# A change to a kernel

A Trainium2 kernel in raw Bass. Each change is traced through the code before it is run; then its result is given, and at the end why.

## The inputs

The reference program's inputs, by name, type and shape:

~~~text
L0_attn_a_x: float32 [1, 2048, 128]
L0_attn_a_Wq: float32 [128, 128]
L0_attn_a_Wk: float32 [128, 128]
L0_attn_a_Wv: float32 [128, 128]
L0_attn_a_Wbeta: float32 [128, 16]
L0_attn_a_Wg: float32 [128, 128]
L0_attn_a_Wout: float32 [128, 128]
L0_attn_a_ln_g: float32 [128]
L0_attn_a_ln_b: float32 [128]
L0_attn_b_W_qkv: float32 [384, 128]
L0_attn_b_proj: float32 [16, 8, 128]
L0_attn_b_W_out: float32 [128, 128]
L0_attn_b_b_out: float32 [128]
L0_ffn_w_g: float32 [128, 8]
L0_ffn_c_fc: float32 [8, 128, 512]
L0_ffn_c_proj: float32 [8, 512, 128]
~~~

## The kernel

This version passes the check below. Parts that the changes do not touch are left out, as marked.

~~~python
from contextlib import ExitStack
import concourse.bass as bass
from concourse import mybir
F32 = mybir.dt.float32
F32R = mybir.dt.float32r
BF16 = mybir.dt.bfloat16
I32 = mybir.dt.int32
ALU = mybir.AluOpType
ACT = mybir.ActivationFunctionType
AX_X = mybir.AxisListType.X
P = 128
TOK = 2048
D = 128
NT = TOK // P
H = 16
HD = D // H
EPS = 1e-5
BK = 512
NB = TOK // BK
# ... lines 20 to 25 stand in the diff
CAP = 640
NS = CAP // P
HALF = CAP // 2
# ... lines 29 to 33 left out
GH = H // NG
# ... lines 35 to 47 left out
def program(nc, x, Wq, Wk, Wv, Wbeta, Wg, Wout, ln_g, ln_b, W_qkv, proj, W_out, b_out, w_g, c_fc, c_proj, out):
# ... lines 49 to 51 left out
    def sem(name):
        return ctx.enter_context(nc.semaphore(name))
    with ctx:
        ps = ctx.enter_context(nc.psum_tensor("ps", [P, 8, BK], F32))
        xres = sb("xres", [P, NT, D])
        xn = sb("xn", [P, NT, D])
        xnT = sb("xnT", [P, TOK])
        ident = sb("ident", [P, P])
# ... lines 60 to 67 left out
        eps_col = sb("eps_col", [P, 1])
# ... lines 69 to 99 left out
        with ExitStack() as a:
            wall = sb("wall", [P, QKVB], F32, a)
# ... lines 102 to 107 left out
            headsum = sb("headsum", [P, 2, 32], F32, a)
            head_of = sb("head_of", [P, H], F32, a)
            beta = sb("beta", [P, TOK], F32, a)
            gate = sb("gate", [P, TOK], F32, a)
            squares = sb("squares", [P, 2, BK], F32, a)
            raw = sb("raw", [P, 2, BK], F32, a)
            norm = sb("norm", [P, TB, 2 * H], F32, a)
            rnorm = sb("rnorm", [P, TB, 2 * H], F32, a)
            rwide = sb("rwide", [P, 2, TB, D], F32, a)
            kT = sb("kT", [P, 2, BK], F32, a)
            vhi = sb("vhi", [P, 2, BK], F32R, a)
            vlo = sb("vlo", [P, 2, BK], F32R, a)
            sel_f = sb("sel_f", [P, HD, P], F32, a)
            sel = sb("sel", [P, HD, P], F32R, a)
            qT = sb("qT", [P, 2, BK], F32, a)
            bkT = sb("bkT", [P, 2, BK], F32, a)
            decay = sb("decay", [P, HD, BK], F32, a)
            state = sb("state", [P, HD, BK], F32, a)
# ... lines 126 to 129 left out
        with ExitStack() as mb:
# ... lines 131 to 150 left out
            expo = sb("expo", [P, 3, 2 * BK], F32, b)
            feat = sb("feat", [P, 4, 2 * BK], F32, b)
            kv_sb = sb("kv_sb", [P, 2, 2 * F], F32, b)
            at_sb = sb("at_sb", [P, 2, 2, BK], F32, b)
# ... lines 155 to 157 left out
            attT = sb("attT", [P, BK], F32, b)
# ... lines 159 to 167 left out
        const_made = sem("const_made")
        slots_clear, y_clear = sem("slots_clear"), sem("y_clear")
        ln_stat, ln_mv, ln_std, ln_rstd, ln_shift, ln_out, xn_turned, xnT_ready = (
            [a_, a_, b_, b_, b_] for a_, b_ in ((sem(f"{name}_a"), sem(f"{name}_b")) for name in
            ("ln_stat", "ln_mv", "ln_std", "ln_rstd", "ln_shift", "ln_out", "xn_turned", "xnT_ready")))
        wT_mm, wT_ready, wbeta_ready = sem("wT_mm"), sem("wT_ready"), sem("wbeta_ready")
        qk_mm, v_mm, beta_mm, gate_mm, sq_ready, raw_ready, sumsq_mm = (
            sem(n) for n in ("qk_mm", "v_mm", "beta_mm", "gate_mm", "sq_ready", "raw_ready", "sumsq_mm"))
        norm_ready, rn_clamped, rn_ready, wide_ready, rep_mm = (
            sem(n) for n in ("norm_ready", "rn_clamped", "rn_ready", "wide_ready", "rep_mm"))
        k_ready, q_ready, bk_ready, vhi_ready, vlo_ready, beta_ready, beta_put, gate_ready = (
            sem(n) for n in ("k_ready", "q_ready", "bk_ready", "vhi_ready", "vlo_ready", "beta_ready", "beta_put",
# ... lines 180 to 187 stand in the diff
        xres_a = sem("xres_a")
        logit_mm, logit_used, route_step = (sem(n) for n in ("logit_mm", "logit_used", "route_step"))
        chosen_ready, rank_mm, rank_used, index_ready, first_put = (
# ... lines 191 to 199 left out
        last_in = [[sem(f"last_in{n}_{c}") for c in range(NB)] for n in range(2)]
# ... lines 201 to 212 left out
            sem(n) for n in ("kv_copied", "kv_turned", "kvl_ready", "at_mm", "at_ready"))
        at_turned, den_ready, rden_ready, att_ready, att_turned, attT_ready, o2_mm, xres_b = (
            sem(n) for n in ("at_turned", "den_ready", "rden_ready", "att_ready", "att_turned",
# ... lines 216 to 226 stand in the diff
        blocks_past = lambda n: NB * (0, 1, 0, 1, 2)[n]
        shifts_past = lambda n: NB * (n == 4)
        row_parts = lambda s: ((0, 2), (2, NS)) if s % NE < NE - 1 else tuple((i, i + 1) for i in range(NS))
# ... lines 230 to 233 left out
        pair_of = lambda n: slice(2 * ((NK + n) % 3), 2 * ((NK + n) % 3) + 2)
# ... lines 235 to 246 left out
        def _(sp):
# ... lines 248 to 257 left out
            def spread(rows, c, i):
                return rows[c].rearrange("(h i) t -> h i t", i=HD)[:, i, :].unsqueeze(1).broadcast_to((H, HD, BK))
            def clear_slots(k, e):
                sp.dma_start(slots_x[k][e * CAP:(e + 1) * CAP, :].rearrange("(p s) d -> p (s d)", s=NS),
                             flat(empty_rows[:])).then_inc(slots_clear, 16)
            def clear_y(k, j):
                sp.dma_start(chosen_rows(k, j), empty_rows[:, 0:TB, 0:D]).then_inc(y_clear, 16)
            sp.wait_ge(zeroed, 1)
            for c in range(NB):
# ... lines 267 to 273 stand in the diff
                    if 1 <= c < 3:
                        clear_slots(c - 1, i)
# ... lines 276 to 279 left out
            def experts(k):
# ... lines 281 to 292 left out
                for e in range(NE):
# ... lines 294 to 304 left out
                    sp.dma_start(flat(xe[:, b, :, :]),
# ... lines 306 to 321 left out
            def stack(c, n):
                for g in range(NG):
                    for r, half in enumerate((0, 1, 0)):
                        sp.dma_start(stk[GR * r:GR * (r + 1), c, g, :].bitcast(F32),
                                     part[GR * g:GR * (g + 1), n, half, c * BK:(c + 1) * BK].bitcast(F32)
# ... lines 327 to 340 left out
            sp.wait_ge(stored, 16 * NB)
        @block.gpsimd
# ... lines 343 to 379 stand in the diff
                pool.memset(low_first[:, :, e], float(NE - e))
            pool.memset(later_tile[:, :, 0:1], 0.0)
            pool.memset(ones_bf[:], 1.0)
            pool.memset(minus_one[:], -1.0)
            pool.iota(rows_x[:, :, D].bitcast(I32).rearrange("p (c s) -> p c s", s=TB), [[BK, KT // TB], [1, TB]], base=0,
                      channel_multiplier=TB).then_inc(ids_made, 1)
            pool.memset(empty_rows[:, :, 0:D], 0.0)
            pool.memset(empty_rows[:, :, D + 1:ROW], 0.0)
# ... lines 388 to 395 stand in the diff
                c, i = divmod(n, HD)
                if i == 0:
                    pool.wait_ge(q_ready, c + 1)
                pool.wait_ge(scan_done, n + 1)
                if c:
                    pool.wait_ge(out_ready, (c - 1) * 2 + i // 4 + 1)
                pool.tensor_tensor(read[:, i, :], state[:, i, :], qT[:, c % 2, :], ALU.mult).then_inc(read_ready, 1)
            def scatter(k, c, n):
# ... lines 404 to 408 left out
                    pool.wait_ge(second_put[(c - 1) % 2], 16 * TB * (k * NB // 2 + (c + 1) // 2))
                pool.indirect_dma_start(
# ... lines 411 to 423 stand in the diff
                        pool.wait_ge(ids_made, 1)
                        pool.wait_ge(slots_clear, 16 * NE * 2)
                    for j in ((0,), (1,), (2,), (3,), (4, 5), (6, 7))[i - 2]:
                        scatter(0, c - 2, j)
            read_product(NSTEP - 1)
# ... lines 429 to 468 left out
            def inverse_root(c):
                tt = slice(TB * c, TB * c + TB)
                pool.wait_ge(ln_mv[4], tiles_past(4) + TB * (c + 1))
                link_root(pool.tensor_scalar(var_eps[:], mv[:, tt, 1], EPS, None, ALU.add))
                link_root(pool.tensor_scalar(guess[:].bitcast(I32), var_eps[:].bitcast(I32), -0.5, float(0x5F3759DF),
                                             ALU.mult, ALU.add))
                link_root(pool.tensor_scalar(half[:], var_eps[:], 0.5, None, ALU.mult))
                y = guess[:]
                for it in range(3):
                    new = rstd[:, tt] if it == 2 else guess[:]
                    link_root(pool.tensor_tensor(y_sq[:], y, y, ALU.mult))
                    link_root(pool.tensor_tensor(y_sq[:], y_sq[:], half[:], ALU.mult))
                    link_root(pool.tensor_scalar(y_sq[:], y_sq[:], -1.0, 1.5, ALU.mult, ALU.add))
                    link_root(pool.tensor_tensor(new, y_sq[:], y, ALU.mult))
                link_root(pool.tensor_scalar(half[:], mv[:, tt, 0], -1.0, None, ALU.mult))
                pool.tensor_tensor(shift[:, tt], half[:], rstd[:, tt], ALU.mult).then_inc(root_ready, 1)
            experts(0)
            pool.wait_ge(w_in, 16 * 6)
            for t in range(NT):
                pool.wait_ge(ln_out[3], NT + t + 1)
# ... lines 489 to 495 left out
        def _(act):
            copy = lambda o, i: act.activation(o, i, ACT.Copy)
            for n, w in enumerate((Wq, Wk, Wv)):
                act.dma_start(wall[:, n * D:(n + 1) * D], w).then_inc(wall_in, 16)
            act.dma_start(wall[:, 3 * D:QKVB], Wbeta).then_inc(wall_in, 16)
            def turned_x(c, bank):
# ... lines 502 to 522 stand in the diff
                         rnorm[:, :, n * H:(n + 1) * H].unsqueeze(3).broadcast_to((P, TB, H, HD))).then_inc(wide_ready, 1)
            def open_beta(c, bank):
                act.wait_ge(beta_mm, c + 1)
                act.activation(beta[:, block_of(c)], ps[:, bank, :], ACT.Sigmoid).then_inc(beta_ready, 1)
            def open_gate(c, bank):
# ... lines 528 to 534 stand in the diff
                act.wait_ge(vlo_ready, c + 1)
                copy(ps[:, 2, :], beta[:, block_of(c)]).then_inc(beta_put, 1)
            def copy_oT(c):
                act.wait_ge(out_ready, 2 * c + 2)
                copy(oT[:], ps[:, 6, :]).then_inc(oT_ready, 1)
            def normalise_o(c):
                act.wait_ge(ln_shift[1], c + 1)
                for t in range(TB):
                    tt = slice(TB * c + t, TB * c + t + 1)
# ... lines 544 to 550 left out
            def ln_root(n, c, moments=None):
                act.wait_ge(ln_mv[n], tiles_past(n) + TB * (c + 1))
                var = mv[:, TB * c:TB * c + TB, 1] if moments is None else moments[:, :, 1]
                act.activation(std[:, TB * c:TB * c + TB], var, ACT.Sqrt, bias=eps_col[:]).then_inc(ln_std[n], 1)
            def ln_rows(n, c):
# ... lines 556 to 563 left out
                for t in range(TB * c, TB * c + TB):
                    act.activation(rows_x[:, t, 0:D], xres[:, t, :], ACT.Identity, scale=rstd[:, t:t + 1],
                                   bias=shift[:, t:t + 1]).then_inc(ln_out[n], 1)
            def second_rows(n, c):
                act.wait_ge(ln_out[n], tiles_past(n) + TB * (c + 1))
                copy(rows_x[:, NT + TB * c:NT + TB * c + TB, 0:D],
                     rows_x[:, TB * c:TB * c + TB, 0:D]).then_inc(rows_made, 1)
            def turned_rows(n, c, bank):
                act.wait_ge(xn_turned[n], blocks_past(n) + c + 1)
                copy(xnT[:, block_of(c)], ps[:, bank, :]).then_inc(xnT_ready[n], 1)
            def stack_proj():
                act.wait_ge(proj_in, 16 * 3 * GH)
                copy(flat(pstk[0:3 * GR, :, :]), flat(projf[:])).then_inc(pstk_ready, 1)
# ... lines 577 to 604 left out
                        j = TB * c
                        act.dma_start(last_got[P // 2:P, n, j:j + TB, :],
                                      chosen_rows(k, KT + n * NT + j)[P // 2:P]).then_inc(last_in[n][c], 16)
# ... lines 608 to 628 stand in the diff
                    one_minus(n + 2)
                if n == 0:
                    square(1)
                    copy_v(1)
                    norms(1)
                if n == 1:
                    turned_x(2, 5)
                    turned_x(3, 6)
                if n == 2:
                    widen(1)
                if n == 3:
                    put_beta(1)
                    open_beta(2, 5)
                    open_beta(3, 6)
# ... lines 643 to 649 left out
                if n == 6:
                    act.wait_ge(wT_mm, 1)
                    for j, w in enumerate((wqT, wkT, wvT, woT)):
                        copy(w[:], ps[:, 7, j * D:(j + 1) * D]).then_inc(wT_ready, 1)
                if i == 0 and 1 <= c < NB - 1:
                    widen(c + 1)
                    copy_v(c + 1)
# ... lines 657 to 678 left out
            for c in range(NB):
                cc = block_of(c)
                act.wait_ge(xn_turned[3], NB + c + 1)
                copy(xnT[:, cc], ps[:, c % 2, :]).then_inc(xnT_ready[3], 1)
# ... lines 683 to 688 left out
                copy(part[:, 0, 0, cc], ps[:, 4 + c % 2, :]).then_inc(khi2_ready, 1)
                act.wait_ge(q2_mm, c + 1)
                copy(part[:, 1, 0, cc], ps[:, 6 + c % 2, :]).then_inc(qhi2_ready, 1)
# ... lines 692 to 697 left out
            def copy_at(c, gp):
# ... lines 699 to 701 left out
                copy(at_sb[:, c % 2, gp, :], ps[:, 6 + gp, :]).then_inc(at_ready, 1)
            def copy_attT(c, bank):
# ... lines 704 to 706 left out
                copy(attT[:], ps[:, bank, :]).then_inc(attT_ready, 1)
# ... lines 708 to 711 left out
            copy(kv_sb[:], ps[:, 6:8, 0:2 * F]).then_inc(kv_copied, 1)
# ... lines 713 to 738 left out
        def _(dve):
# ... lines 740 to 745 left out
                    dve.bn_aggr(mv[:, t, :], stats[:, t, :]).then_inc(ln_mv[0], 1)
            def norm_x(c):
                for t in range(TB * c, TB * c + TB):
# ... lines 749 to 763 stand in the diff
                    dve.wait_ge(beta_put, c)
                dve.tensor_tensor(bkT[:, c % 2, :], kT[:, c % 2, :], ps[:, 2, :] if c else beta[:, block_of(c)],
                                  ALU.mult).then_inc(bk_ready, 1)
                dve.wait_ge(bk_ready, c + 1)
            def unit_q(c):
# ... lines 769 to 782 stand in the diff
                i = n % HD
                dve.wait_ge(decay_ready, n + 1)
                dve.wait_ge(update_ready, n + 1)
                if n >= HD:
                    dve.wait_ge(read_ready, n - HD + 1)
                dve.tensor_tensor_scan(out=state[:, i, :], data0=decay[:, i, :], data1=ps[:, 3 + n % 2, :],
                                       initial=state[:, i, BK - 1:BK], op0=ALU.mult,
                                       op1=ALU.add).then_inc(scan_done, 1)
# ... lines 791 to 797 left out
            def open_gates(c):
                dve.wait_ge(nT_ready, c + 1)
                dve.tensor_tensor(gated[:], ps[:, 5, :], gate[:, block_of(c)], ALU.mult).then_inc(gated_ready, 1)
            def add_a(c):
                dve.wait_ge(y_mm, c + 1)
                rows = flat(xres[:, TB * c:TB * c + TB, :])
# ... lines 804 to 817 left out
            def ln_scale(n, c, moments=None):
                tt = slice(TB * c, TB * c + TB)
# ... lines 820 to 822 left out
                dve.reciprocal(rstd[:, tt], std[:, tt]).then_inc(ln_rstd[n], 1)
                dve.wait_ge(ln_rstd[n], done)
                dve.scalar_tensor_tensor(out=shift[:, tt], in0=mean, scalar=-1.0, in1=rstd[:, tt],
                                         op0=ALU.mult, op1=ALU.mult).then_inc(ln_shift[n], 1)
            def choose(k, c, lg, ranked, lg2):
# ... lines 828 to 830 left out
                for kk, src in enumerate((lg, lg2)):
                    link(dve.tensor_reduce(top[:, kk, :], src, AX_X, ALU.max))
                    link(dve.tensor_tensor(ranked, src, wide(top[:, kk, :]), ALU.is_equal))
                    link(dve.tensor_tensor(ranked, ranked, low_first[:], ALU.mult))
                    link(dve.tensor_reduce(best[:, kk, :], ranked, AX_X, ALU.max))
                    link(dve.tensor_tensor(by_tile(kk), ranked, wide(best[:, kk, :]), ALU.is_equal))
                    if kk == 0:
                        dve.scalar_tensor_tensor(out=lg2, in0=by_tile(0), scalar=-1e30, in1=lg, op0=ALU.mult,
                                                 op1=ALU.add).then_inc(logit_used, 1)
                        dve.wait_ge(logit_used, k * NB + c + 1)
                dve.tensor_tensor_scan(out=upto[:, c, :, :, :].rearrange("p k e t -> p (k e t)"),
                                       data0=flat(later_tile[:]),
                                       data1=chosen[:, c, :, :, :].rearrange("p k e t -> p (k e t)"),
                                       initial=0.0, op0=ALU.mult, op1=ALU.add).then_inc(chosen_ready, 1)
# ... lines 845 to 847 left out
            def locate(k, c, ranks, place):
                dve.wait_ge(rank_mm, k * NB + c + 1)
                for kk in range(2):
                    ins = dve.tensor_tensor(
                        table[:, 2 * kk:2 * kk + 2, :, :], ranks[:, 2 * kk:2 * kk + 2, :, :],
                        chosen[:, c, kk, :, :].rearrange("p e t -> p t e").unsqueeze(1).broadcast_to((P, 2, TB, NE)),
                        ALU.mult)
                ins.then_inc(rank_used, 1)
                dve.wait_ge(rank_used, k * NB + c + 1)
                link(dve.tensor_reduce(place, table[:], AX_X, ALU.add))
                link(dve.tensor_scalar(dropped[:], place[:, 1:3, :], float(CAP), FAR, ALU.is_ge, ALU.mult))
# ... lines 859 to 884 stand in the diff
            for n in range(NSTEP + HD + 2):
                c, i = divmod(n, HD)
# ... lines 887 to 892 stand in the diff
                if n == 3:
                    unit_k(1)
                if n == 4:
                    unit_q(1)
                if i == 0 and c >= 2:
                    choose(0, c - 2, small(0), small(1), small(2))
                if i == 1 and 1 <= c < NB - 1:
                    low_v(c + 1)
# ... lines 901 to 905 left out
                if i == 2 and 1 <= c < NB - 1:
                    unit_k(c + 1)
# ... lines 908 to 911 left out
                if i == 5 and 1 <= c < NB - 1:
                    unit_q(c + 1)
# ... lines 914 to 918 left out
                if i == 7 and c + 2 < NB:
                    clamp(c + 2)
            def mix_early(k, c):
                dve.wait_ge(got_in[c], 32 * (k + 1))
                first = flat(got[:, TB * c:TB * c + TB, :])
                dve.tensor_tensor(first, first, flat(got[:, NT + TB * c:NT + TB * c + TB, :]),
                                  ALU.add).then_inc(mix_first, 1)
                dve.wait_ge(mix_first, k * NB + c + 1)
                rows = flat(xres[:, TB * c:TB * c + TB, :])
# ... lines 928 to 934 left out
            def experts(k):
                def turned_in(e):
# ... lines 937 to 941 left out
                    dve.tensor_copy(xeT[:, b, :], flat(ps[:, 0:2, :])[:, 0:CAP]).then_inc(xeT_ready, 1)
                turned_in(0)
                for e in range(NE):
# ... lines 945 to 960 left out
                    else:
                        dve.tensor_copy(ids_f[:], xe[:, b, :, D].bitcast(I32)).then_inc(id_step, 1)
                        dve.wait_ge(id_step, 3 * (2 * k + b) + 1)
                        dve.tensor_scalar(second_id[:], ids_f[:], float(TOK), -float(TOK), ALU.is_ge,
                                          ALU.mult).then_inc(id_step, 1)
# ... lines 966 to 973 left out
                    for n, (i0, i1) in enumerate(row_parts(s)):
                        dve.wait_ge(ye_mm, parts_past(s) + n + 1)
                        dve.tensor_tensor(ye[:, b, i0 * D:i1 * D].rearrange("p (i d) -> p i d", d=D),
                                          ps[:, bank_of(s, n), 0:(i1 - i0) * D].rearrange("p (i d) -> p i d", d=D),
                                          slot_w[:, b, i0:i1].unsqueeze(2).broadcast_to((P, i1 - i0, D)),
                                          ALU.mult).then_inc(ye_ready, 1)
# ... lines 980 to 991 left out
            def norm_chunk(c):
                tt = slice(TB * c, TB * c + TB)
                dve.wait_ge(ln_std[3], NB + c + 1)
                dve.reciprocal(rstd[:, tt], std[:, tt]).then_inc(ln_rstd[3], 1)
                dve.wait_ge(ln_rstd[3], NB + c + 1)
                for t in range(TB * c, TB * c + TB):
                    dve.tensor_scalar(xn[:, t, :], xres[:, t, :], mv[:, t, 0:1], rstd[:, t:t + 1],
                                      ALU.subtract, ALU.mult).then_inc(ln_out[3], 1)
# ... lines 1000 to 1026 left out
            def divide(c, gp):
# ... lines 1028 to 1035 left out
                dve.reciprocal(rden[:, gp, :, :], den[:, gp, :, :]).then_inc(rden_ready, 1)
# ... lines 1037 to 1044 left out
            def add_b(c, bank):
# ... lines 1046 to 1048 left out
                dve.tensor_tensor(rows, ps[:, bank, :], rows, ALU.add).then_inc(xres_b, 1)
# ... lines 1050 to 1054 left out
            heads = ps[:, 6, :].rearrange("p (q a g r) -> p q a g r", q=2, a=2, g=4)
            for a_ in range(2):
                cols = slice((HD + 1) * a_, (HD + 1) * (a_ + 1))
                dve.tensor_copy(kvl[:, :, a_, :, cols], heads[:, :, a_, :, cols]).then_inc(kvl_ready, 1)
# ... lines 1059 to 1090 left out
        def _(pe):
            def mm(o, lhsT, rhs, start=True, stop=True, **kw):
                return pe.matmul(o, lhsT, rhs, start=start, stop=stop, **kw)
            def turn_x(c, bank):
                for t in range(TB * c, TB * c + TB):
                    pe.wait_ge(ln_out[0], t + 1)
                    ins = pe.transpose(ps[:, bank, (t % TB) * P:(t % TB + 1) * P], xn[:, t, :], ident[:])
                ins.then_inc(xn_turned[0], 1)
            def project_qk(c):
# ... lines 1100 to 1107 stand in the diff
                if c >= 2:
                    pe.wait_ge(bk_ready, c)
                mm(ps[:, 2, :], wall[:, 2 * D:3 * D], xnT[:, block_of(c)]).then_inc(v_mm, 1)
            def project_beta(c, bank):
                pe.wait_ge(xnT_ready[0], c + 1)
                mm(ps[:, bank, :], wbeta[:], xnT[:, block_of(c)]).then_inc(beta_mm, 1)
# ... lines 1114 to 1134 stand in the diff
                if i == 0:
                    pe.wait_ge(vlo_ready, c + 1)
                if n >= 2:
                    pe.wait_ge(scan_done, n - 1)
                mm(ps[:, 3 + n % 2, :], sel[:, i, :], vhi[:, c % 2, :], stop=False)
                mm(ps[:, 3 + n % 2, :], sel[:, i, :], vlo[:, c % 2, :], start=False).then_inc(vrep_ready, 1)
            def sum_heads(c, par):
                pe.wait_ge(read_ready, c * HD + 4 * par + 4)
                if par == 0 and c:
                    pe.wait_ge(oT_ready, c)
                for im in range(4):
                    ins = mm(ps[32 * im:32 * im + 32, 6, :], headsum[:, par, :], read[:, 4 * par + im, :],
                             start=par == 0, stop=par == 1, tile_position=(0, 32 * im))
                ins.then_inc(out_ready, 1)
# ... lines 1149 to 1155 stand in the diff
                    ins = pe.transpose(ps[:, 7, t * P:(t + 1) * P], oT[:, t * P:(t + 1) * P], ident[:])
                ins.then_inc(o_turned, 1)
            def turn_n(c):
# ... lines 1159 to 1161 left out
                for t in range(TB):
                    ins = pe.transpose(ps[:, 5, t * P:(t + 1) * P], otok[:, t, :], ident[:])
                ins.then_inc(n_turned, 1)
            def out_a(c):
                pe.wait_ge(gated_ready, c + 1)
                for t in range(TB):
                    ins = mm(ps[:, 7, t * P:(t + 1) * P], gated[:, t * P:(t + 1) * P], wout[:])
                ins.then_inc(y_mm, 1)
            def turn_rows(n, c, bank):
                for t in range(TB * c, TB * c + TB):
                    pe.wait_ge(ln_out[n], tiles_past(n) + t + 1)
                    ins = pe.transpose(ps[:, bank, (t % TB) * P:(t % TB + 1) * P], rows_x[:, t, 0:D], ident[:])
                ins.then_inc(xn_turned[n], 1)
            def logits(n, c, bank):
                pe.wait_ge(xnT_ready[n], blocks_past(n) + c + 1)
                for t in range(TB * c, TB * c + TB):
                    ins = mm(ps[:, bank, (t % TB) * NE:(t % TB + 1) * NE], xnT[:, t * P:(t + 1) * P], wg_sb[:])
                ins.then_inc(logit_mm, 1)
            def rank(k, c, bank):
                out = ps[:, bank, P:2 * P].rearrange("p (r t e) -> p r t e", r=4, e=NE)
# ... lines 1182 to 1186 left out
                mm(out, ones_bf[:], base_share[:].unsqueeze(2).broadcast_to((P, 4, TB, NE)), stop=False)
                for b in range(c):
                    first, second = (upto[:, b, kk, :, TB - 1] for kk in range(2))
                    mm(out[:, 0:3, :, :], ones_bf[:], first.unsqueeze(1).unsqueeze(2).broadcast_to((P, 3, TB, NE)),
                       start=False, stop=False)
                    mm(out[:, 2, :, :], ones_bf[:], second.unsqueeze(1).broadcast_to((P, TB, NE)), start=False, stop=False)
                    mm(out[:, 3, :, :], minus_bf[:], second.unsqueeze(1).broadcast_to((P, TB, NE)), start=False, stop=False)
# ... lines 1194 to 1197 left out
                mm(out[:, 3, :, :], minus_bf[:], up[:, 1, :, :], start=False, stop=False)
                mm(out[:, 0:2, :, :], before_bf[:], twice(ch[:, 0, :, :]), start=False, stop=False)
                mm(out[:, 2, :, :], before_bf[:], ch[:, 1, :, :], start=False, stop=False)
                mm(out[:, 3, :, :], after_bf[:], ch[:, 1, :, :], start=False).then_inc(rank_mm, 1)
            def experts(k):
                pe.wait_ge(cproj_in, 16)
                pe.wait_ge(cfc_in, 16 * (k + 1))
                def turn_in(e):
# ... lines 1206 to 1210 left out
                    for i in range(NS):
                        ins = pe.transpose(ps[:, i // TB, (i % TB) * P:(i % TB + 1) * P], xe[:, b, i, 0:D], ident[:])
                    ins.then_inc(xe_turned, 1)
                turn_in(0)
                for e in range(NE):
# ... lines 1216 to 1218 left out
                    for f in range(NF):
                        if s * NF + f >= 2:
                            pe.wait_ge(h_ready, s * NF + f - 1)
                        for a_ in range(2):
                            ins = mm(ps[:, 2 + 2 * (f % 2) + a_, 0:HALF], cfc_sb[:, e, f * P:(f + 1) * P],
# ... lines 1224 to 1227 left out
                    for n, (i0, i1) in enumerate(row_parts(s)):
                        if s and n < 2:
                            pe.wait_ge(ye_ready, parts_past(s) - 1 + n)
                        for i in range(i0, i1):
                            for f in range(NF):
                                if i == 0:
                                    pe.wait_ge(h_ready, s * NF + f + 1)
                                ins = mm(ps[:, bank_of(s, n), (i - i0) * P:(i - i0 + 1) * P],
                                         hT[:, b, f, i * P:(i + 1) * P], cproj_sb[:, e, f, :],
# ... lines 1237 to 1261 stand in the diff
                if n == 1:
                    turn_x(2, 5)
                    pe.wait_ge(beta_ready, 2)
                    turn_x(3, 6)
                if n == 2:
                    expand(1)
                    project_beta(2, 5)
                    project_beta(3, 6)
                if n == 4:
                    pe.wait_ge(w_in, 16 * 6)
                    for j in range(NB):
                        if j < 2:
                            pe.wait_ge(beta_ready, 3 + j)
                        else:
# ... lines 1276 to 1282 stand in the diff
                    ins.then_inc(wT_mm, 1)
                if i == 0 and 1 <= c < NB - 1:
                    project_v(c + 1)
# ... lines 1286 to 1289 left out
                if i == 1 and 1 <= c < NB - 1:
                    expand(c + 1)
# ... lines 1292 to 1305 left out
                if i == 6 and c + 2 < NB:
                    project_qk(c + 2)
                if i == 7 and c + 2 < NB:
                    sum_squares(c + 2)
# ... lines 1310 to 1312 left out
            def turn_chunk(c):
                if c >= 2:
                    pe.wait_ge(xnT_ready[3], NB + c - 1)
                for t in range(TB * c, TB * c + TB):
                    pe.wait_ge(ln_out[3], NT + t + 1)
                    ins = pe.transpose(ps[:, c % 2, (t % TB) * P:(t % TB + 1) * P], xn[:, t, :], ident[:])
                ins.then_inc(xn_turned[3], 1)
            def project(c):
                cc = slice(c * BK, (c + 1) * BK)
                pe.wait_ge(xnT_ready[3], NB + c + 1)
# ... lines 1323 to 1329 left out
                mm(ps[:, 4 + c % 2, :], wkT[:], xnT[:, cc]).then_inc(k2_mm, 1)
                if c >= 2:
                    pe.wait_ge(qlo2_ready, c - 1)
                mm(ps[:, 6 + c % 2, :], wqT[:], xnT[:, cc]).then_inc(q2_mm, 1)
# ... lines 1334 to 1475 left out
~~~

## The check

Each version is built for the chip and then run in the instruction-level simulator with its race detector on. The run must end, and the outputs must be finite and agree with the reference within bounds. A version can fail by a data race, a semaphore race, a deadlock, NaN or inf, wrong values, a read of memory that it has not written, or a refusal by the build. The simulator fills memory that was never written with NaN and refuses most reads of bytes that still belong to an earlier tile.

## Change 1, to the kernel above

~~~diff
--- before.py
+++ after.py
@@ -20,6 +20,7 @@
 TB = BK // P
 QKVB = 3 * D + H
 NSTEP = NB * HD
+N_FIRST = 2
 NE = 8
 FF = 4 * D
 NF = FF // P
@@ -180,8 +181,8 @@
                              "gate_ready"))
         k_out, sel_made, vrep_ready = sem("k_out"), sem("sel_made"), sem("vrep_ready")
         decay_in = [sem(f"decay_in{i}") for i in range(HD)]
-        carry_zero, product_ready, update_ready, decay_ready, scan_done, read_ready, out_ready, oT_ready = (
-            sem(n) for n in ("carry_zero", "product_ready", "update_ready", "decay_ready", "scan_done", "read_ready",
+        first_made, product_ready, update_ready, decay_ready, scan_done, read_ready, out_ready, oT_ready = (
+            sem(n) for n in ("first_made", "product_ready", "update_ready", "decay_ready", "scan_done", "read_ready",
                              "out_ready", "oT_ready"))
         o_turned, otok_ready, n_turned, nT_ready, gated_ready, y_mm = (
             sem(n) for n in ("o_turned", "otok_ready", "n_turned", "nT_ready", "gated_ready", "y_mm"))
@@ -216,11 +217,12 @@
                              "attT_ready", "o2_mm", "xres_b"))
         stored = sem("stored")
         root_step, root_ready = sem("root_step"), sem("root_ready")
-        N_CONST = 8
+        N_CONST = 4
         block = ctx.enter_context(nc.Block())
         x_t = x.rearrange("a (t p) d -> p (a t) d", p=P)
         out_t = out.rearrange("a (t p) d -> p (a t) d", p=P)
         flat = lambda ap: ap.rearrange("p a b -> p (a b)")
+        halves_of = lambda ap: ap.rearrange("p (t n h) -> p t n h", n=2, h=H)
         chosen_rows = lambda k, j: chosen_y[k][j * P:(j + TB) * P, :].rearrange("(p s) d -> p s d", s=TB)
         block_of = lambda c: slice(c * BK, (c + 1) * BK)
         tiles_past = lambda n: NT * (0, 1, 0, 1, 2)[n]
@@ -267,7 +269,7 @@
                 sp.wait_ge(k_ready, c + 1)
                 sp.dma_start(k_rows[c], kT[:, c % 2, :]).then_inc(k_out, 16)
                 sp.wait_ge(k_out, 16 * (c + 1))
-                for i in range(HD):
+                for i in range(N_FIRST if c == 0 else 0, HD):
                     if c:
                         sp.wait_ge(scan_done, (c - 1) * HD + i + 1)
                     sp.dma_start(decay[:, i, :], spread(k_rows, c, i)).then_inc(decay_in[i], 16)
@@ -343,37 +345,42 @@
         def _(pool):
             pool.memset(eps_col[:], EPS).then_inc(const_made, 1)
             pool.memset(ident[:], 0.0)
+            pool.memset(head_of[:], 1.0).then_inc(const_made, 1)
+            pool.wait_ge(const_made, 2)
+            pool.affine_select(out=ident[:], in_=ident[:], compare_op=ALU.not_equal, fill=1.0, base=0,
+                               pattern=[[-1, P]], channel_multiplier=1)
+            pool.affine_select(out=head_of[:], in_=head_of[:], compare_op=ALU.is_ge, fill=0.0, base=0,
+                               pattern=[[-HD, H]], channel_multiplier=1).then_inc(const_made, 1)
+            pool.wait_ge(const_made, 3)
+            pool.affine_select(out=head_of[:], in_=head_of[:], compare_op=ALU.is_ge, fill=0.0, base=HD - 1,
+                               pattern=[[HD, H]], channel_multiplier=-1).then_inc(const_made, 1)
+            pool.wait_ge(ln_out[0], TB)
+            pool.memset(sel_f[:], 0.0)
             pool.memset(before_bf[:], -1.0)
             pool.memset(after_bf[:], 1.0)
             pool.memset(minus_bf[:], -1.0)
-            pool.memset(head_of[:], 1.0)
-            for par in range(2):
-                by_head = headsum[:, par, :].rearrange("p (h two) -> p h two", two=2)
+            heads = [headsum[:, par, :].rearrange("p (h two) -> p h two", two=2) for par in range(2)]
+            for par, by_head in enumerate(heads):
                 pool.memset(by_head[:, :, par], 1.0)
                 pool.memset(by_head[:, :, 1 - par], 0.0)
             pool.memset(base_share[:], 0.0)
-            pool.memset(sel_f[:], 0.0)
             pool.memset(later_tile[:], 1.0).then_inc(const_made, 1)
-            pool.wait_ge(const_made, 2)
-            pool.affine_select(out=ident[:], in_=ident[:], compare_op=ALU.not_equal, fill=1.0, base=0,
-                               pattern=[[-1, P]], channel_multiplier=1)
-            heads = [head_of[:]] + [headsum[:, par, :].rearrange("p (h two) -> p h two", two=2)[:, :, par]
-                                    for par in range(2)]
-            for by_head in heads:
-                pool.affine_select(out=by_head, in_=by_head, compare_op=ALU.is_ge, fill=0.0, base=0,
+            pool.wait_ge(const_made, 5)
+            pool.affine_select(out=sel_f[:].rearrange("p i (h j) -> p i h j", j=HD),
+                               in_=sel_f[:].rearrange("p i (h j) -> p i h j", j=HD),
+                               compare_op=ALU.not_equal, fill=1.0, base=0,
+                               pattern=[[-1, HD], [-HD, H], [0, HD]], channel_multiplier=1).then_inc(sel_made, 1)
+            for par, by_head in enumerate(heads):
+                pool.affine_select(out=by_head[:, :, par], in_=by_head[:, :, par], compare_op=ALU.is_ge, fill=0.0, base=0,
                                    pattern=[[-HD, H]], channel_multiplier=1).then_inc(const_made, 1)
-            pool.wait_ge(const_made, 5)
-            for by_head in heads:
-                pool.affine_select(out=by_head, in_=by_head, compare_op=ALU.is_ge, fill=0.0, base=HD - 1,
-                                   pattern=[[HD, H]], channel_multiplier=-1).then_inc(const_made, 1)
+            pool.wait_ge(const_made, 7)
+            for par, by_head in enumerate(heads):
+                pool.affine_select(out=by_head[:, :, par], in_=by_head[:, :, par], compare_op=ALU.is_ge, fill=0.0,
+                                   base=HD - 1, pattern=[[HD, H]], channel_multiplier=-1).then_inc(const_made, 1)
             pool.affine_select(out=before_bf[:], in_=before_bf[:], compare_op=ALU.is_ge, fill=0.0, base=0,
                                pattern=[[-1, P]], channel_multiplier=1)
             pool.affine_select(out=after_bf[:], in_=after_bf[:], compare_op=ALU.is_ge, fill=0.0, base=-1,
                                pattern=[[-1, P]], channel_multiplier=1)
-            pool.affine_select(out=sel_f[:].rearrange("p i (h j) -> p i h j", j=HD),
-                               in_=sel_f[:].rearrange("p i (h j) -> p i h j", j=HD),
-                               compare_op=ALU.not_equal, fill=1.0, base=0,
-                               pattern=[[-1, HD], [-HD, H], [0, HD]], channel_multiplier=1).then_inc(sel_made, 1)
             for e in range(NE):
                 pool.memset(base_share[:, 0, e:e + 1], float(NS * e))
                 pool.memset(base_share[:, 3, e:e + 1], float(NS * (e + 1)))
@@ -388,8 +395,8 @@
             pool.memset(empty_rows[:, :, D:D + 1].bitcast(I32), int(FAR)).then_inc(zeroed, 1)
             def decay_product(n):
                 c, i = divmod(n, HD)
-                pool.wait_ge(decay_in[i], 16 * (c + 1))
-                if i == 0:
+                pool.wait_ge(decay_in[i], 16 * (c + (i >= N_FIRST)))
+                if i == 0 or n == N_FIRST:
                     pool.wait_ge(bk_ready, c + 1)
                 pool.tensor_tensor(decay[:, i, :], decay[:, i, :], bkT[:, c % 2, :], ALU.mult).then_inc(product_ready, 1)
             def read_product(n):
@@ -411,13 +418,13 @@
                     out=slots_x[k], out_offset=bass.IndirectOffsetOnAxis(ap=put_at[:, c, kk, t:t + 1], axis=0),
                     in_=rows_x[:, kk * NT + c * TB + t, :], in_offset=None, bounds_check=NE * CAP - 1,
                     oob_is_err=False).then_inc(second_put[c % 2] if kk else first_put, 16)
-            for n in range(3):
+            for n in range(N_FIRST, 5):
                 decay_product(n)
             for n in range(NSTEP):
                 c, i = divmod(n, HD)
                 if n:
                     read_product(n - 1)
-                if n + 3 < NSTEP:
+                if 5 <= n + 3 < NSTEP:
                     decay_product(n + 3)
                 if c >= 2 and i >= 2 and n + 1 < NSTEP:
                     if c == 2 and i == 2:
@@ -502,21 +509,37 @@
                 act.wait_ge(xn_turned[0], c + 1)
                 copy(xnT[:, block_of(c)], ps[:, bank, :]).then_inc(xnT_ready[0], 1)
             def square(c):
-                act.wait_ge(qk_mm, c + 1)
-                act.activation(flat(squares[:]), flat(ps[:, 0:2, :]), ACT.Square).then_inc(sq_ready, 1)
+                act.wait_ge(qk_mm, c + 2)
+                mine = slice(0, 2) if c else slice(0, 1)
+                act.activation(flat(squares[:, mine, :]), flat(ps[:, mine, :]), ACT.Square).then_inc(sq_ready, 1)
                 if c:
                     act.wait_ge(k_ready, c)
                     act.wait_ge(q_ready, c)
-                copy(flat(raw[:]), flat(ps[:, 0:2, :])).then_inc(raw_ready, 1)
+                copy(flat(raw[:, mine, :]), flat(ps[:, mine, :])).then_inc(raw_ready, 1)
+            def square_k0():
+                act.wait_ge(qk_mm, 1)
+                act.activation(squares[:, 1, :], ps[:, 1, :], ACT.Square).then_inc(sq_ready, 1)
+            def norms_k0():
+                act.wait_ge(sumsq_mm, 1)
+                act.activation(norm[:, :, H:2 * H], halves_of(ps[:, 7, 0:TB * 2 * H])[:, :, 1, :],
+                               ACT.Sqrt).then_inc(norm_ready, 1)
+                copy(raw[:, 1, :], ps[:, 1, :]).then_inc(raw_ready, 1)
             def copy_v(c):
                 act.wait_ge(v_mm, c + 1)
                 copy(vhi[:, c % 2, :], ps[:, 2, :]).then_inc(vhi_ready, 1)
             def norms(c):
-                act.wait_ge(sumsq_mm, c + 1)
-                act.activation(flat(norm[:]), ps[:, 7, 0:TB * 2 * H], ACT.Sqrt).then_inc(norm_ready, 1)
-            def widen(c):
-                act.wait_ge(rn_ready, c + 1)
-                for n in (1, 0):
+                act.wait_ge(sumsq_mm, c + 2)
+                if c:
+                    act.activation(flat(norm[:]), ps[:, 7, 0:TB * 2 * H], ACT.Sqrt).then_inc(norm_ready, 1)
+                else:
+                    act.activation(norm[:, :, 0:H], halves_of(ps[:, 7, 0:TB * 2 * H])[:, :, 0, :],
+                                   ACT.Sqrt).then_inc(norm_ready, 1)
+            def widen(c, kinds=(1, 0)):
+                for n in kinds:
+                    if c == 0 and n:
+                        act.wait_ge(rn_ready, 1)
+                    else:
+                        act.wait_ge(rn_ready, c + 2)
                     if c:
                         act.wait_ge(rep_mm, 2 * c - n)
                     copy(rwide[:, n, :, :].rearrange("p t (h d) -> p t h d", d=HD),
@@ -528,7 +551,10 @@
                 act.wait_ge(gate_mm, c + 1)
                 act.activation(gate[:, block_of(c)], ps[:, bank, :], ACT.Silu).then_inc(gate_ready, 1)
             def one_minus(n):
-                act.wait_ge(product_ready, n + 1)
+                if n < N_FIRST:
+                    act.wait_ge(first_made, n + 2)
+                else:
+                    act.wait_ge(product_ready, n - N_FIRST + 1)
                 act.activation(decay[:, n % HD, :], decay[:, n % HD, :], ACT.Identity, scale=-1.0,
                                bias=1.0).then_inc(decay_ready, 1)
             def put_beta(c):
@@ -608,21 +634,26 @@
             act.wait_ge(const_made, 1)
             act.activation(norm[:, 0, 0:1], eps_col[:], ACT.Sqrt)
             ln_root(0, 0)
-            turned_x(0, 5)
             act.wait_ge(wall_in, 16 * 4)
             copy(wbeta[:].rearrange("p (h d) -> p h d", d=HD),
                  wall[:, 3 * D:QKVB].unsqueeze(2).broadcast_to((P, H, HD))).then_inc(wbeta_ready, 1)
+            act.activation(norm[:, 1, 0:1], eps_col[:], ACT.Sigmoid)
+            turned_x(0, 5)
+            open_beta(0, 6)
+            act.activation(norm[:, 2, 0:1], eps_col[:], ACT.Sqrt)
+            square_k0()
+            norms_k0()
+            copy_v(0)
+            widen(0, (1,))
+            square(0)
             act.wait_ge(ln_mv[0], NT)
             act.activation(std[:, TB:NT], mv[:, TB:NT, 1], ACT.Sqrt, bias=eps_col[:]).then_inc(ln_std[0], NB - 1)
-            square(0)
-            copy_v(0)
             norms(0)
             turned_x(1, 5)
-            widen(0)
-            open_beta(0, 6)
+            one_minus(0)
+            widen(0, (0,))
+            one_minus(1)
             open_beta(1, 6)
-            one_minus(0)
-            one_minus(1)
             for n in range(NSTEP + HD):
                 c, i = divmod(n, HD)
                 if n + 2 < NSTEP:
@@ -749,15 +780,30 @@
                     dve.tensor_scalar(xn[:, t, :], xres[:, t, :], mv[:, t, 0:1], rstd[:, t:t + 1],
                                       ALU.subtract, ALU.mult).then_inc(ln_out[0], 1)
             def clamp(c):
-                dve.wait_ge(norm_ready, c + 1)
+                dve.wait_ge(norm_ready, c + 2)
                 if c:
                     dve.wait_ge(wide_ready, 2 * c)
                 dve.tensor_scalar(rnorm[:], norm[:], 1e-12, None, ALU.max).then_inc(rn_clamped, 1)
-                dve.wait_ge(rn_clamped, c + 1)
+                dve.wait_ge(rn_clamped, c + 2)
                 dve.reciprocal(rnorm[:], rnorm[:]).then_inc(rn_ready, 1)
+            def clamp_k0():
+                dve.wait_ge(norm_ready, 1)
+                dve.tensor_scalar(rnorm[:, :, H:2 * H], norm[:, :, H:2 * H], 1e-12, None, ALU.max).then_inc(rn_clamped, 1)
+                dve.wait_ge(rn_clamped, 1)
+                dve.reciprocal(rnorm[:, :, H:2 * H], rnorm[:, :, H:2 * H]).then_inc(rn_ready, 1)
+            def clamp_q0():
+                dve.wait_ge(norm_ready, 2)
+                dve.tensor_scalar(rnorm[:, :, 0:H], norm[:, :, 0:H], 1e-12, None, ALU.max).then_inc(rn_clamped, 1)
+                dve.wait_ge(rn_clamped, 2)
+                dve.reciprocal(rnorm[:, :, 0:H], rnorm[:, :, 0:H]).then_inc(rn_ready, 1)
+            def first_decay(i):
+                dve.wait_ge(vrep_ready, 2 * i + 1)
+                dve.tensor_tensor(decay[:, i, :], ps[:, 6 - i, :], bkT[:, 0, :], ALU.mult).then_inc(first_made, 1)
             def unit_k(c):
                 dve.wait_ge(rep_mm, 2 * c + 1)
-                dve.tensor_tensor(kT[:, c % 2, :], raw[:, 1, :], ps[:, 0, :], ALU.mult).then_inc(k_ready, 1)
+                if c == 0:
+                    dve.wait_ge(raw_ready, 1)
+                dve.tensor_tensor(kT[:, c % 2, :], raw[:, 1, :], ps[:, 1, :], ALU.mult).then_inc(k_ready, 1)
                 dve.wait_ge(k_ready, c + 1)
                 dve.wait_ge(beta_ready, c + 1)
                 if c:
@@ -769,14 +815,14 @@
                 dve.wait_ge(rep_mm, 2 * c + 2)
                 if c >= 2:
                     dve.wait_ge(read_ready, HD * (c - 1))
-                dve.tensor_tensor(qT[:, c % 2, :], raw[:, 0, :], ps[:, 1, :], ALU.mult).then_inc(q_ready, 1)
+                dve.tensor_tensor(qT[:, c % 2, :], raw[:, 0, :], ps[:, 0, :], ALU.mult).then_inc(q_ready, 1)
             def low_v(c):
                 dve.wait_ge(vhi_ready, c + 1)
                 dve.tensor_tensor(vlo[:, c % 2, :], ps[:, 2, :], vhi[:, c % 2, :].bitcast(F32),
                                   ALU.subtract).then_inc(vlo_ready, 1)
             def update(n):
                 c = n // HD
-                dve.wait_ge(vrep_ready, n + 1)
+                dve.wait_ge(vrep_ready, n + 1 + min(n + 1, N_FIRST))
                 dve.tensor_tensor(ps[:, 3 + n % 2, :], ps[:, 3 + n % 2, :], bkT[:, c % 2, :],
                                   ALU.mult).then_inc(update_ready, 1)
             def scan(n):
@@ -859,26 +905,24 @@
                 dve.tensor_tensor(put_at[:, c, :, :], place[:, 0:4:3, :], dropped[:],
                                   ALU.add).then_inc(index_ready, 1)
             stats_x(0)
-            dve.memset(state[:, :, BK - 1:BK], 0.0).then_inc(carry_zero, 1)
+            dve.memset(state[:, :, BK - 1:BK], 0.0).then_inc(first_made, 1)
             dve.wait_ge(ln_std[0], 1)
             dve.reciprocal(rstd[:, 0:TB], std[:, 0:TB]).then_inc(ln_rstd[0], 1)
             dve.wait_ge(ln_rstd[0], 1)
             norm_x(0)
             for c in range(1, NB):
                 stats_x(c)
+            dve.wait_ge(sel_made, 1)
+            dve.tensor_copy(sel[:], sel_f[:]).then_inc(sel_made, 1)
+            clamp_k0()
+            low_v(0)
+            unit_k(0)
             dve.wait_ge(ln_std[0], NB)
             dve.reciprocal(rstd[:, TB:NT], std[:, TB:NT]).then_inc(ln_rstd[0], NB - 1)
             dve.wait_ge(ln_rstd[0], NB)
             norm_x(1)
-            dve.wait_ge(sel_made, 1)
-            dve.tensor_copy(sel[:], sel_f[:]).then_inc(sel_made, 1)
-            low_v(0)
-            clamp(0)
-            unit_k(0)
-            unit_q(0)
-            norm_x(2)
-            norm_x(3)
-            dve.wait_ge(carry_zero, 1)
+            first_decay(0)
+            dve.wait_ge(first_made, 1)
             dve.wait_ge(ids_made, 1)
             small = lambda n: ps[:, 5, 2 * P * (n > 0) + TB * NE * n:2 * P * (n > 0) + TB * NE * (n + 1)].rearrange(
                 "p (t e) -> p t e", e=NE)
@@ -887,6 +931,13 @@
                 if n < NSTEP:
                     update(n)
                     scan(n)
+                if n == 0:
+                    first_decay(1)
+                    clamp_q0()
+                if n == 1:
+                    unit_q(0)
+                    norm_x(2)
+                    norm_x(3)
                 if n == 1:
                     low_v(1)
                     clamp(1)
@@ -1100,8 +1151,11 @@
                 if c:
                     pe.wait_ge(k_ready, c)
                     pe.wait_ge(q_ready, c)
-                mm(ps[:, 0, :], wall[:, 0:D], xnT[:, block_of(c)])
-                mm(ps[:, 1, :], wall[:, D:2 * D], xnT[:, block_of(c)]).then_inc(qk_mm, 1)
+                if c:
+                    mm(ps[:, 1, :], wall[:, D:2 * D], xnT[:, block_of(c)])
+                mm(ps[:, 0, :], wall[:, 0:D], xnT[:, block_of(c)]).then_inc(qk_mm, 1)
+            def project_k0():
+                mm(ps[:, 1, :], wall[:, D:2 * D], xnT[:, block_of(0)]).then_inc(qk_mm, 1)
             def project_v(c):
                 if c == 1:
                     pe.wait_ge(vlo_ready, 1)
@@ -1114,21 +1168,26 @@
             def project_gate(c, bank):
                 mm(ps[:, bank, :], wgate[:], xnT[:, block_of(c)]).then_inc(gate_mm, 1)
             def sum_squares(c):
-                pe.wait_ge(sq_ready, c + 1)
+                pe.wait_ge(sq_ready, c + 2)
                 if c == 2:
                     pe.wait_ge(wT_ready, 4)
                 if c >= 3:
                     pe.wait_ge(ln_shift[2], c - 2)
                 for t in range(TB):
-                    for n in range(2):
+                    for n in range(2 if c else 1):
                         ins = mm(ps[:, 7, (2 * t + n) * H:(2 * t + n + 1) * H], squares[:, n, t * P:(t + 1) * P], head_of[:])
                 ins.then_inc(sumsq_mm, 1)
-            def expand(c):
-                pe.wait_ge(raw_ready, c + 1)
-                for n, bank in ((1, 0), (0, 1)):
+            def sum_squares_k0():
+                pe.wait_ge(sq_ready, 1)
+                for t in range(TB):
+                    ins = mm(ps[:, 7, (2 * t + 1) * H:(2 * t + 2) * H], squares[:, 1, t * P:(t + 1) * P], head_of[:])
+                ins.then_inc(sumsq_mm, 1)
+            def expand(c, kinds=(1, 0)):
+                for n in kinds:
+                    pe.wait_ge(raw_ready, 1 if c == 0 and n else c + 2)
                     pe.wait_ge(wide_ready, 2 * c + 2 - n)
                     for t in range(TB):
-                        ins = pe.transpose(ps[:, bank, t * P:(t + 1) * P], rwide[:, n, t, :], ident[:])
+                        ins = pe.transpose(ps[:, n, t * P:(t + 1) * P], rwide[:, n, t, :], ident[:])
                     ins.then_inc(rep_mm, 1)
             def repeat_v(n):
                 c, i = divmod(n, HD)
@@ -1149,7 +1208,7 @@
             def turn_o(c):
                 pe.wait_ge(oT_ready, c + 1)
                 if c + 2 < NB:
-                    pe.wait_ge(norm_ready, c + 3)
+                    pe.wait_ge(norm_ready, c + 4)
                 if c:
                     pe.wait_ge(ln_shift[2], c)
                 for t in range(TB):
@@ -1237,25 +1296,37 @@
                                          start=f == 0, stop=f == NF - 1)
                         ins.then_inc(ye_mm, 1)
             pe.wait_ge(const_made, N_CONST)
+            for _ in range(0):
+                pe.transpose(ps[:, 7, 0:P], ident[:], ident[:])
             turn_x(0, 5)
             pe.wait_ge(wall_in, 16 * 4)
-            pe.wait_ge(xnT_ready[0], 1)
-            project_qk(0)
-            project_v(0)
-            sum_squares(0)
             pe.wait_ge(wbeta_ready, 1)
             project_beta(0, 6)
-            turn_x(1, 5)
-            expand(0)
+            project_k0()
+            sum_squares_k0()
+            project_v(0)
+            project_qk(0)
+            expand(0, (1,))
             pe.wait_ge(beta_ready, 1)
-            project_beta(1, 6)
+            pe.wait_ge(k_ready, 1)
+            pe.wait_ge(sel_made, 1)
+            mm(ps[:, 6, :], sel_f[:, 0, :], kT[:, 0, :]).then_inc(vrep_ready, 1)
+            sum_squares(0)
+            pe.wait_ge(const_made, 9)
             pe.wait_ge(sel_made, 2)
             repeat_v(0)
+            pe.wait_ge(xnT_ready[0], 1)
+            mm(ps[:, 5, :], sel_f[:, 1, :], kT[:, 0, :]).then_inc(vrep_ready, 1)
+            pe.wait_ge(first_made, 3)
+            turn_x(1, 5)
+            expand(0, (0,))
+            project_beta(1, 6)
+            repeat_v(1)
             project_qk(1)
             project_v(1)
             for n in range(NSTEP + HD + 2):
                 c, i = divmod(n, HD)
-                if n + 1 < NSTEP:
+                if 1 < n + 1 < NSTEP:
                     repeat_v(n + 1)
                 if n == 0:
                     sum_squares(1)
@@ -1276,7 +1347,7 @@
                             pe.wait_ge(gate_ready, j - 1)
                         project_gate(j, 5 + j % 2)
                 if n == 5:
-                    pe.wait_ge(norm_ready, 2)
+                    pe.wait_ge(norm_ready, 3)
                     pe.wait_ge(wnat_in, 32)
                     for j in range(4):
                         ins = pe.transpose(ps[:, 7, j * D:(j + 1) * D], wnat[:, j, :], ident[:])
~~~

### Trace

1. Hunks in the diff's order.
- Constants: `N_FIRST = 2`; `carry_zero` becomes `first_made`; `N_CONST` goes from 8 to 4; `halves_of` is added.
- SP: for c=0 the `decay` DMA starts at i=2.
- Pool constants: reordered, with a new `pool.wait_ge(ln_out[0], TB)`; counts on `const_made` and `sel_made` move.
- Pool `decay_product`: n starts at 2, with new wait values on `decay_in` and `bk_ready`.
- ACT helpers: `square`, `norms` and `widen` are split by k and q; `one_minus` waits on `first_made` for n<2.
- ACT prologue: new order around `turned_x(1, 5)` and `one_minus(0)`.
- DVE helpers: `clamp_k0`, `clamp_q0`, `first_decay` (bank 6-i); banks 0 and 1 are swapped in `unit_k`/`unit_q`; `update` has a new `vrep_ready` target.
- DVE prologue and loop: `first_decay(0)` sits before the loop, `first_decay(1)` at n==0.
- PE helpers: k0 split, `expand` by kind, `turn_o` waits `norm_ready` at c+4.
- PE prologue: selector matmuls into banks 6 and 5, a wait on `first_made` 3, `repeat_v(1)` moved forward; the `norm_ready` wait at n==5 becomes 3.

2. Pool constants. `const_made` runs: eps 1, `head_of` memset 2, `head_of` select 3, second select 4, `later_tile` 5, two `headsum` selects 6 and 7, two more 8 and 9. Is `ident` ready at PE's wait for 4? Its select is issued before the two counted `head_of` selects. Each Pool core takes its own share in order, and completion needs all eight cores, so 4 covers it. `headsum` is first read by `sum_heads`, after PE's wait for 9. `before_bf` and `after_bf` are now selected after `sel_made` 1, so that count no longer covers them. `rank` depends on `chosen_ready`, produced by DVE after `dve.wait_ge(ids_made, 1)`, and `ids_made` comes from a later Pool iota. That closes the suspicion.

3. `pool.wait_ge(ln_out[0], TB)` needs `norm_x(0)`, which needs `ln_std[0]` 1 from ACT's `ln_root(0, 0)`; ACT needs only `const_made` 1 there besides DVE's statistics. No circle appears in these lines.

4. First k phase. PE's `project_beta(0, 6)` waits `xnT_ready[0]` 1, so `project_k0`, which has no wait, reads a written `xnT`. `qk_mm` becomes 1; ACT's `square_k0` raises `sq_ready` to 1; `sum_squares_k0` raises `sumsq_mm` to 1; `norms_k0` raises `norm_ready` to 1 and then `raw_ready` to 1. DVE's `clamp_k0` raises `rn_ready` to 1; `widen(0, (1,))` raises `wide_ready` to 1; `expand(0, (1,))` waits `raw_ready` 1 and `wide_ready` 2*0+2-1 = 1, and overwrites bank 1 only after ACT copied it. `rep_mm` 1 then lets `unit_k(0)` run. `project_qk(0)` gives `qk_mm` 2 for `square(0)`, and `sum_squares(0)` waits `sq_ready` 2, which follows ACT's read of bank 7. This phase moves forward.

5. `vrep_ready` on PE: selector 0 gives 1, `repeat_v(0)` gives 2, selector 1 gives 3, `repeat_v(1)` gives 4. `first_decay(0)` waits 1, `update(0)` waits 0+1+1 = 2, `first_decay(1)` waits 3, `update(1)` waits 1+1+2 = 4, `update(2)` waits 5. The targets agree. Bank 6 is rewritten by selector 0 after `beta_ready` 1, when `open_beta(0, 6)` has read it.

6. `first_made`: the `state` memset gives 1, `first_decay(0)` 2, `first_decay(1)` 3. `one_minus(0)` waits 2 and `one_minus(1)` waits 3. All three increments are on DVE's queue in that order, so the counts are right in themselves.

7. Can `first_made` reach 3? PE has, in order: selector 1 into `ps[:, 5, :]`, then `pe.wait_ge(first_made, 3)`, then `turn_x(1, 5)`. The third increment is `first_decay(1)`, placed under `if n == 0:` after `update(0)` and `scan(0)`. `scan(0)` begins with `dve.wait_ge(decay_ready, n + 1)`, that is 1. The printed producer of `decay_ready` is `one_minus` on ACT, whose first call is `one_minus(0)`.

8. Where does ACT stand then? Its prologue after the change reads `norms(0)`, `turned_x(1, 5)`, `one_minus(0)`, `widen(0, (0,))`, `one_minus(1)`. `turned_x(1, 5)` opens with `act.wait_ge(xn_turned[0], c + 1)`, a wait for 2. After `turn_x(0, 5)` the count is 1, and the second increment belongs to `turn_x(1, 5)`, behind PE's wait. `xn_turned[0]` and `xn_turned[1]` share a semaphore, but a `turn_rows(1, ...)` would be PE work for later row normalisation, behind the same stopped PE queue.

9. The circle: ACT at `turned_x(1, 5)` waits for PE's `turn_x(1, 5)`; PE waits for `first_made` 3 from DVE's `first_decay(1)`; DVE is at `scan(0)`, waiting for `decay_ready` 1 from ACT's `one_minus(0)`, queued behind `turned_x(1, 5)`. The Trainium skill's PSUM page states that ScalarE and VectorE queues are strict FIFO, so neither can step over its wait. Values at the stop: `xn_turned[0]` 1, `first_made` 2, `decay_ready` 0.

10. Could Pool break it? Its `decay_product(2)` raises `product_ready` only, which `one_minus(2)` consumes later on the same ACT queue. SP raises `decay_in` only. Neither touches the three semaphores.

11. Remaining places, briefly. `turn_o` c+4 and the n==5 wait of 3 match `norm_ready` having one extra increment from the split. `decay_in` waits of c for i<2 and c+1 otherwise match SP's skipped DMAs. `unit_q` reads bank 0 and `expand` writes bank n, so the swap is consistent. The selector matmuls use fp32 operands and one bank each, 512 columns.

12. Weighing: nothing printed before the circle shows a race or an unwritten read, and the circle does not depend on timing, since every edge is a wait or a FIFO order. The forecast is a deadlock in the prologue, with ACT, PE and DVE stopped at the first scan.

Verdict before the run: it deadlocks (chance of passing: 3 in 100).

### Result

The version deadlocked.

~~~text
DeadlockException: Deadlock detected!
simulate(): machine quiescent with 13 timeline(s) still parked — deadlock:
  Core 0: DVE waits for ACT, ACT waits for PE, PE waits for DVE.
  Core 0: DVE is stuck at I-2166 (EventSemaphore, just before kernel.py:834): decay_ready (Sem167) is 0 and must be >= 1. ACT I-1320 (Activation, kernel.py:558) would add 1, but comes 1 instruction after I-1318, where ACT is stuck; 31 more instructions would add to it.
  Core 0: ACT is stuck at I-1318 (Activation, kernel.py:504): xn_turned_a (Sem126) is 1 and must be >= 2. PE I-3636 (Matmult, kernel.py:1148) would add 1, but comes 4 instructions after I-3629, where PE is stuck; 2 more instructions wo
~~~

## Trying a fix

Step 9 found this circle: `decay_ready` 0 on DVE, `xn_turned_a` 1 on ACT, and PE's wait for `first_made` 3, its printed message cut. ACT's order is one link of it: the fix puts `one_minus(0)` ahead of `turned_x(1, 5)`. PE's wait must stay, because it protects bank 5.

~~~diff
--- before.py
+++ after.py
@@ -650,6 +650,6 @@
             act.activation(std[:, TB:NT], mv[:, TB:NT, 1], ACT.Sqrt, bias=eps_col[:]).then_inc(ln_std[0], NB - 1)
             norms(0)
+            one_minus(0)
             turned_x(1, 5)
-            one_minus(0)
             widen(0, (0,))
             one_minus(1)
~~~

`one_minus(0)` needs only `first_made` 2, so `scan(0)` and `first_decay(1)` can follow, and PE turns block 1. `clamp_q0` then frees `widen(0, (0,))`, and `one_minus(1)` frees `scan(1)` before `unit_q(0)`. No count or buffer changes. The remaining risk is a race or wrong value after the prologue that the deadlock hid; the printed counts of `norm_ready`, `raw_ready` and `product_ready` agree. Chance of passing: 85 in 100.

The patched version passed the check.

The run confirms that the circle is gone and that no second fault within the check's reach was hidden behind it; the patched version was not run on a chip. The swap cures the fault and adds no wait. It gives up ACT's copy of block 1 ahead of `one_minus(0)`; all of the change's hunks stay otherwise. The code shows another place to mend, untested: `first_decay(1)` ahead of `scan(0)` on DVE.

## Why change 1 failed

The deciding rule is in the code's waits and order, with strict FIFO for ScalarE and VectorE from the Trainium skill's PSUM page: an engine stopped at a wait cannot issue the work behind it that would end the wait.

Before the change, `turned_x(1, 5)` could safely stand ahead of `one_minus(0)`, because PE's `turn_x(1, 5)` waited for no result of the scan. No wait in the circle can be met, so a chip should hang too (not run).

The trace in hindsight. Step 9 decided it. `xn_turned` 1 and `decay_ready` 0 are confirmed, while `first_made` 2 follows from the code and is not printed.

Step 10 is false in "SP raises `decay_in` only": SP also raises `k_out` and `slots_clear`, though none of the three semaphores of the circle. The recounts in step 2 of `const_made` to 9 and in step 5 of `vrep_ready` 1 to 4, with the `update` targets 2, 4, 5, hold.

Step 2's "`rank` depends on `chosen_ready`" rests on left-out PE lines; the first run stopped too early to test it, and the patched version ran to the end without a race there. Step 1 is wrong in one detail: the `bk_ready` wait in `decay_product` keeps its value `c + 1`, and only the condition in front of it changes.

To carry over. When a wait is added or moved ahead of work that another engine needs, or such work is moved behind a wait, follow the awaited increment back through each producer's queue, and check that none of those queues stops earlier on the work now held behind the wait.
